# A change to a kernel

A Trainium2 kernel in raw Bass. Each change is traced through the code before it is run; then its result is given, and at the end why.

## The inputs

The reference program's inputs, by name, type and shape:

~~~text
x: float32 [3125, 64]
src: int32 [53125]
dst: int32 [53125]
edge_attr_16: float32 [53125, 16]
L0_gnn_W1: float32 [64, 64]
L0_gnn_b1: float32 [64]
L0_gnn_W2: float32 [64, 64]
L0_gnn_b2: float32 [64]
L0_gnn_gamma: float32 [64]
L0_gnn_beta: float32 [64]
L1_gnn_W1: float32 [64, 256]
L1_gnn_b1: float32 [256]
L1_gnn_W2: float32 [256, 256]
L1_gnn_b2: float32 [256]
L1_gnn_W3: float32 [256, 64]
L1_gnn_b3: float32 [64]
L2_gnn_enc_W: float32 [64, 64]
L2_gnn_enc_b: float32 [64]
L2_gnn_msg_W1: float32 [3, 144, 64]
L2_gnn_msg_b1: float32 [3, 64]
L2_gnn_msg_W2: float32 [3, 64, 64]
L2_gnn_msg_b2: float32 [3, 64]
L2_gnn_gru_Wih: float32 [3, 64, 192]
L2_gnn_gru_Whh: float32 [3, 64, 192]
L2_gnn_gru_bih: float32 [3, 192]
L2_gnn_gru_bhh: float32 [3, 192]
L2_gnn_ro_W1: float32 [64, 64]
L2_gnn_ro_b1: float32 [64]
L2_gnn_ro_W2: float32 [64, 64]
L2_gnn_ro_b2: float32 [64]
L3_gnn_W1: float32 [64, 64]
L3_gnn_a_src1: float32 [64]
L3_gnn_a_dst1: float32 [64]
L3_gnn_b1: float32 [64]
L3_gnn_W2: float32 [64, 64]
L3_gnn_a_src2: float32 [64]
L3_gnn_a_dst2: float32 [64]
L3_gnn_b2: float32 [64]
~~~

## The kernel

This version passes the check below. Parts that the changes do not touch are left out, as marked.

~~~python
from contextlib import ExitStack
import concourse.bass as bass
from concourse import mybir
F32 = mybir.dt.float32
I32 = mybir.dt.int32
I16 = mybir.dt.int16
BF16 = mybir.dt.bfloat16
F8 = mybir.dt.float8e4
ALU = mybir.AluOpType
ACT = mybir.ActivationFunctionType
AX = mybir.AxisListType
P = 128
N, E, D = 3125, 53125, 64
NT = -(-N // P)
NP = NT * P
COLS, GROUPS = 8, 4
SPAN = COLS * GROUPS
L = -(-E // P)
L = -(-L // SPAN) * SPAN
EP = P * L
NG = L // COLS
TRIPS = L // SPAN
RING, QRING, ERING = 8, 4, 4
W = D + 1
WG = D + 2
WX = D + 3
HID = 256
EF = 16
CH = 512
NC = -(-NP // CH)
# ... lines 31 to 33 left out
NLAYER = 3
# ... lines 35 to 71 left out
def arranged(phase):
# ... lines 73 to 76 left out
    table = {"gin": "sqrt", "gat": "exp"}.get(phase[:3])
    left = [(part, name, c) for c in range(NC) for name in names for part in "FW" if part == "W" or is_filled(name)]
    while left:
# ... lines 80 to 97 left out
        if needs != table:
            length, table = length + 1.3, needs
# ... lines 100 to 121 left out
        self.first = next(j for j in range(GROUPS) if hot[j])
# ... lines 123 to 133 left out
class Pass:
# ... lines 135 to 144 left out
    def mixes(self, q):
        return 2 <= self.k < 5 and q == len(TILES) - 1
# ... lines 147 to 150 left out
TILES = [range(0, 7), range(7, 13), range(13, 19), range(19, NT)]
UMAX = 12
HOT, LAST = Hot((3, 3, 3, 3)), Hot((0, 0, 3, 3))
MIXED = 64 + 3 * EF
KEPT = 3
KEEPING = 2
SOURCED = 5
STEP, TOP, PEAK = 4194304.0, 1024.0, 32.0
PASSES = ([Pass(0, HOT, LAST), Pass(1, HOT, LAST)] + [Pass(2 + l, HOT, LAST) for l in range(NLAYER)]
# ... lines 160 to 169 left out
EBANK = 6
# ... lines 171 to 184 left out
class Chain:
    def __init__(self, eng, sem):
        self.eng, self.sem, self.n = eng, sem, 0
    def link(self, ins):
        ins.then_inc(self.sem, 1)
        self.n += 1
        self.eng.wait_ge(self.sem, self.n)
    def mark(self, ins):
        ins.then_inc(self.sem, 1)
        self.n += 1
        return self.n
def build(nc, a, out):
    with ExitStack() as ctx:
# ... lines 198 to 215 left out
        big = sb("big", [P, 8 * NP])
        PLACE = {0: 0, 2: 1, 3: 2, 4: 3, 5: 4, 7: 5, 6: 6, 1: 7}
        FM = [big[:, PLACE[k] * NP:(PLACE[k] + 1) * NP] for k in range(8)]
        spans = sb("spans", [P, NP])
        src_i = sb("src_i", [P, L], I32)
        dst_f = sb("dst_f", [P, L + 1])
# ... lines 222 to 225 left out
        xN = sb("xN", [P, NT, D])
        nodes = sb("nodes", [P, NT * (W + WG)])
        yN = nodes[:, 0:NT * W].rearrange("p (t d) -> p t d", t=NT)
# ... lines 229 to 241 left out
        opener = sb("opener", [P, 6 * W], BF16)
# ... lines 243 to 250 left out
        first = sb("first", [P, NT])
# ... lines 252 to 266 left out
        below = sb("below", [P, 2])
# ... lines 268 to 298 left out
        w_e_parts = sb("w_e_parts", [P, 3, NLAYER * D], BF16)
# ... lines 300 to 310 left out
        gwx = sb("gwx", [D, 2, WX])
        g_a = sb("g_a", [D, 2, 3])
        g_b0, g_b1 = sb("g_b0", [D, 1]), sb("g_b1", [P, D])
        def split_of(way):
            return FM[7].bitcast(BF16)[:, 0:NT * 3 * way.fetched].rearrange("p (t j) -> p t j", t=NT)
# ... lines 316 to 327 left out
        def made_tiles(way, q):
            size, n = UMAX * P, len(way.by_scalar(q))
            first = KEPT * q if way.k == 0 else way.by_scalar(q).start
# ... lines 331 to 342 left out
        zeros = gN.rearrange("p t d -> p (t d)")[:, 0:2 * L]
        dst_i = gN.rearrange("p t d -> p (t d)")[:, 2 * L:3 * L - 14].bitcast(I32)
        dst_tail = ad_e[:].rearrange("p l o -> p (l o)")[:, 0:14].bitcast(I32)
        ps = ctx.enter_context(nc.psum_tensor("ps", [P, 8, 512], F32))
# ... lines 347 to 350 left out
        rows_ready, rows_in, rows_used = sem("rows_ready"), sem("rows_in"), sem("rows_used")
# ... lines 352 to 355 left out
        filled, done_a, done_v = sem("filled"), sem("done_a"), sem("done_v")
        vchain = sem("vchain")
        split_ready, numbered = sem("split_ready"), sem("numbered")
        src_hot_in = [sem(f"src_hot_in{s}") for s in range(2)]
        hot_ready, hot_used = sem("hot_ready"), sem("hot_used")
        hot_kept, hot_fed = ([sem(f"{name}{q}") for q in range(len(TILES))] for name in ("hot_kept", "hot_fed"))
# ... lines 362 to 371 left out
        edge_product, edge_added = sem("edge_product"), sem("edge_added")
# ... lines 373 to 375 left out
        sums_in = [sem(f"sums_in{c}") for c in range(NC)]
# ... lines 377 to 389 left out
        def done(name, c):
            return (done_a if WHO[name] == "A" else done_v), DONE_AT[name, c]
        src_d, dst_d, x_d, ef_d = a["src"], a["dst"], a["x"], a["edge_attr_16"]
# ... lines 393 to 401 stand in the diff
        def chunk_of(table, c):
            return table.rearrange("(t p) d -> p t d", p=P)[:, tiles(c).start:tiles(c).stop]
        def chunk(x, c, width=D):
            return x[:, tiles(c).start:tiles(c).stop, 0:width]
        def rows_of(k, g):
            return ringG[:, slot_of(k, g), 0:COLS * PASSES[k].width]
        def last_row_of(k):
            w = PASSES[k].width
# ... lines 410 to 421 left out
        weight_loads = [
# ... lines 423 to 442 left out
            (g_b0[:], a["L3_gnn_b1"].unsqueeze(1)), (g_b1[:], a["L3_gnn_b2"].partition_broadcast(P)),
# ... lines 444 to 455 left out
        def store(eng, c):
            eng.wait_ge(normed, c + 1)
            if c < NC - 1:
                eng.dma_start(chunk_of(out[0:(NC - 1) * CH], c), chunk(yN, c)).then_inc(out_done, 16)
            else:
                eng.dma_start(out[c * CH:N], yN[0:N - c * CH, NT - 1, 0:D]).then_inc(out_done, 16)
        block = ctx.enter_context(nc.Block())
        @block.sync
        def _(sp):
            sp.dma_start(src_i[:], src_d).then_inc(src_in, 16)
            sp.dma_start(hot_stage, a["hot_src"]).then_inc(hot_src_in, 16)
            sp.dma_start(xN[:], x_d.rearrange("(t p) d -> p t d", p=P)).then_inc(x_in, 16)
            sp.dma_start(dst_i, dst_d[:, 0:L - 14]).then_inc(edges_in, 16)
            sp.dma_start(dst_tail, dst_d[:, L - 14:L]).then_inc(edges_in, 16)
            sp.dma_start(beside_i[1:P, 0:1], dst_d[0:P - 1, L - 1:L]).then_inc(edges_in, 16)
# ... lines 471 to 511 left out
            def trip(k, i, l=None, after_first=None):
# ... lines 513 to 515 left out
                for j in range(GROUPS):
# ... lines 517 to 524 left out
                    if k and i + 2 < TRIPS:
                        feed_piece(k, i + 2, j)
# ... lines 527 to 531 left out
            def feed_piece(k, i, q):
                way, m = PASSES[k], k * TRIPS + i
                if i == 0:
                    sp.wait_ge(bank_done, BANKS_BEFORE[k])
                elif q < len(TILES) - 1:
                    sp.wait_ge(hot_used, (len(TILES) - 1) * (m - 1) + q + 1)
                else:
                    sp.wait_ge(bank_done, BANKS_BEFORE[k] + i * way.banks)
                sp.dma_start(fed_tiles(way, q), kept[q][i * P:(i + 1) * P, (way.fed(q).start - TILES[q].start) * UMAX * P // 2:
                                                                 (way.fed(q).stop - TILES[q].start) * UMAX * P // 2]
                             ).then_inc(hot_fed[q], 16)
            def feed_unit(k, i):
                for q in range(len(TILES)):
                    feed_piece(k, i, q)
# ... lines 546 to 552 left out
            def store_features(n):
                sp.wait_ge(ef_split, n + 1)
                for k, (x, _) in enumerate(COMBOS):
# ... lines 556 to 564 left out
            sp.dma_start(first_d[0:NP].rearrange("(t p) o -> p (t o)", p=P), first[:]).then_inc(first_out, 16)
            sp.dma_start(first_d[NP:NP + 1], tail[P - 1:P, 1:2]).then_inc(first_out, 16)
            def load_first():
                sp.wait_ge(first_out, 32)
                sp.dma_start(nxt[:], first_d[1:NP + 1].rearrange("(t p) o -> p (t o)", p=P)).then_inc(first_in, 16)
                row = first_d.rearrange("n o -> (n o)")
                sp.dma_start(FM[1], row[0:NP].partition_broadcast(P)).then_inc(first_in, 16)
                sp.dma_start(FM[6], row[1:NP + 1].partition_broadcast(P)).then_inc(first_in, 16)
# ... lines 573 to 576 left out
            for k, (_, y) in enumerate(COMBOS):
                sp.dma_start(w_e_mix[k * EF:(k + 1) * EF], w_e_parts[k * EF:(k + 1) * EF, y]).then_inc(w_e_in, 16)
            next_sources(1)
            for c in range(NC):
# ... lines 581 to 587 stand in the diff
            for i in range(TRIPS):
                trip(1, i)
                if i < 8:
# ... lines 591 to 594 left out
            for l in range(NLAYER):
                next_sources(2 + l)
                for g in range(ERING):
                    load_edges(l, g)
                for c in range(NC):
# ... lines 600 to 612 stand in the diff
                load_hot_edges(l, 1)
# ... lines 614 to 624 stand in the diff
                for i in range(TRIPS):
                    trip(5 + l, i)
            for c in range(0, NC, 2):
                store(sp, c)
            sp.wait_ge(out_done, 16 * NC)
        @block.gpsimd
        def _(pool):
            def made(ins, n):
                ins.then_inc(consts_made, 1)
                pool.wait_ge(consts_made, n)
            def gather(out_ap, table, index):
                return pool.indirect_dma_start(out=out_ap, out_offset=None, in_=table,
                                               in_offset=bass.IndirectOffsetOnAxis(ap=index, axis=0))
            def scatter(table, index, in_ap):
                return pool.indirect_dma_start(out=table, out_offset=bass.IndirectOffsetOnAxis(ap=index, axis=0),
                                               in_=in_ap, in_offset=None, bounds_check=EP - 1, oob_is_err=False)
            def gather_group(k, g):
                way, s, j = PASSES[k], slot_of(k, g), g % GROUPS
                table = x_d if k == 0 else tab[k][:, :]
# ... lines 644 to 646 left out
                for u in range(way.unit(g // GROUPS).cold(j)):
                    c = g * COLS + u
                    gather(ringG[:, s, u * way.width:(u + 1) * way.width], table, src_i[:, c:c + 1]
                           ).then_inc(gathered[s], 16)
            def gather_pass(k):
                if k:
                    pool.wait_ge(table_out, 16 * NC * k)
                for g in range(NG):
                    gather_group(k, g)
            def gather_sums(k):
# ... lines 657 to 659 left out
                for c in range(NC):
# ... lines 661 to 667 left out
            made(pool.iota(tail_i[:], pattern=[[1, 2]], base=L - 1, channel_multiplier=L), 5)
            made(pool.iota(row_i[:], pattern=[[1, 1]], base=0, channel_multiplier=1), 6)
            made(pool.iota(FM[1].bitcast(I32), pattern=[[1, NP]], base=0, channel_multiplier=0), 7)
# ... lines 671 to 677 left out
            for l in range(NLAYER):
# ... lines 679 to 682 left out
                pool.wait_ge(qtable_out, 16 * NC * (l + 1))
# ... lines 684 to 686 left out
            for l in range(2):
# ... lines 688 to 693 left out
                pool.wait_ge(adtab_out, 16 * NC * (l + 1))
# ... lines 695 to 698 left out
        def _(act):
            def evict(k, i, banks=None):
# ... lines 701 to 704 left out
                if i == 0 and 2 <= k < 5 and banks.start == 0:
                    act.wait_ge(q_scattered, 16 * NT * (k - 1))
                    act.wait_ge(qtable_out, 16 * NC * (k - 1))
                    act.wait_ge(table_out, 16 * NC * k)
# ... lines 709 to 715 left out
            def keep_piece(k, i, q):
                way = PASSES[k]
                size, first = UMAX * P // 2, way.by_scalar(q).start - TILES[q].start
                act.wait_ge(lent_ready, len(TILES) * (k * TRIPS + i) + q + 1)
                act.dma_start(kept[q][i * P:(i + 1) * P, first * size:(first + len(way.by_scalar(q))) * size],
                              made_tiles(way, q)).then_inc(hot_kept[q], 16)
            def make_lent(k, i, q):
# ... lines 723 to 727 left out
                if k < KEEPING and i:
                    act.wait_ge(hot_kept[q], 16 * (k * TRIPS + i))
                if i == 0:
                    if q == 0 and k == 0:
                        act.wait_ge(numbered, 1)
                    elif q == 0:
                        act.wait_ge(bank_done, BANKS_BEFORE[k])
                        if k >= 2:
                            act.wait_ge(*done(f"pq{k - 2}", NC - 1))
# ... lines 737 to 740 left out
                for t in way.by_scalar(q):
                    ins = nc.scalar.activation(needed(way, hot_of(way)[t]), needed(way, src_hot[m % 2]),
                                               ACT.Abs_reciprocal_sqrt, bias=node_minus[:, t:t + 1], scale=STEP, saturate=False)
                ins.then_inc(lent_ready, 1)
            def zero_starts(g):
                act.dma_start(q_g[:, g * ZERO_W:(g + 1) * ZERO_W], zeros[:, 0:ZERO_W]).then_inc(zeros_out, 16)
            def clip(l, g):
                act.wait_ge(edge_summed, l * NG + g + 1)
                nc.scalar.activation(rows_of(2 + l, g), rows_of(2 + l, g), ACT.Relu).then_inc(clipped, 1)
# ... lines 750 to 789 left out
            def drain(out_ap, in_ap, fn, bias=0.0):
                return nc.scalar.activation(out_ap, in_ap, fn, bias=bias)
            def run_wave(phase, work):
                for name, c in wave(phase):
                    if WHO[name] == "A":
                        if is_filled(name):
                            act.wait_ge(*FILL(name, c))
                        work[name](c, cols(c)).then_inc(done_a, 1)
            def bank(c, lo=0, hi=D):
                n = cols(c)
                return ps[lo:hi, c, 0:n.stop - n.start]
            def turn_to(array, rows=D):
                return lambda c, n: drain(array[0:rows, n], bank(c, 0, rows), ACT.Copy)
            def deviation(out_ap, squares):
                return nc.scalar.activation(out_ap, squares, ACT.Sqrt, bias=eps[:], scale=1.0 / D)
            def std(prev):
                def go(c, n):
                    act.wait_ge(*done(prev, c))
                    t = tiles(c)
                    return deviation(rstd[:, t.start:t.stop], stat[:, t.start:t.stop])
                return go
# ... lines 811 to 817 left out
            def attention_table(c, n):
# ... lines 819 to 833 left out
            for q in range(len(TILES)):
                act.wait_ge(hot_kept[q], 16 * TRIPS)
# ... lines 836 to 842 left out
            for l in range(2):
                nc.scalar.copy(gwx[:, l, 0:1], ps[0:D, 6, 4 * l:4 * l + 1])
                ins = nc.scalar.copy(gwx[:, l, W:WX], ps[0:D, 6, 4 * l + 1:4 * l + 3])
            ins.then_inc(prep_drained, 1)
            nc.scalar.activation(bn[:, 3:4], eps[0:D], ACT.Sqrt)
            run_wave("gin0", {
                "l0_T": turn_to(FM[0]),
                "l0_w1": lambda c, n: drain(FM[1][0:D, n], bank(c), ACT.Relu, c0[:, 0:1]),
                "l0_w2": lambda c, n: drain(FM[2][0:D, n], bank(c), ACT.Identity, c0[:, 1:2])})
# ... lines 852 to 854 left out
            run_wave("gin0_end", {
                "l0_bn": lambda c, n: nc.scalar.activation(FM[1][0:D, n], FM[2][0:D, n], ACT.Relu, bias=bn[:, 7:8],
                                                           scale=bn[:, 5:6]),
                "l0_square": square("l0_back"), "l0_std": std("l0_spread")})
            act_pass(1)
            for q in range(len(TILES)):
                act.wait_ge(hot_kept[q], 16 * TRIPS * KEEPING)
            run_wave("gin1", {
                "l1_T": turn_to(FM[0]),
                "l1_w1a": lambda c, n: drain(FM[1][:, n], bank(c, 0, P), ACT.Relu, c1[:, 0:1]),
                "l1_w1b": lambda c, n: drain(FM[2][:, n], bank(c, 0, P), ACT.Relu, c1[:, 1:2]),
                "l1_w2a": lambda c, n: drain(FM[3][:, n], bank(c, 0, P), ACT.Relu, c1[:, 2:3]),
                "l1_w2b": lambda c, n: drain(FM[4][:, n], bank(c, 0, P), ACT.Relu, c1[:, 3:4]),
                "l1_std": std("l1_back"), "l2_T": turn_to(FM[1])})
            for l in range(NLAYER):
                act_pass(2 + l)
                if l == 0:
                    run_wave("enc", {"enc": lambda c, n: drain(STATE[:, n], bank(c, D, P), ACT.Identity, enc_b[D:P])})
                def gates(c, n, l=l):
                    drain(FM[4][D:P, n], bank(c), ACT.Sigmoid, b_z[0:D, l, 0:1])
                    return drain(FM[3][D:P, n], bank(c, D, P), ACT.Sigmoid, b_r[D:P, l, 0:1])
                def new_value(c, n, l=l):
                    act.wait_ge(*done(f"cell{l}", c))
                    return drain(FM[5][D:P, n], FM[5][D:P, n], ACT.Tanh, b_n[D:P, l, 0:1])
                run_wave(f"gru{l}", {
# ... lines 880 to 886 stand in the diff
                nc.scalar.activation(tail_max[:, 1:2], tail_max[:, 1:2], ACT.Exp).then_inc(tail_scale, 1)
                def node_weights(c, n, l=l):
                    act.wait_ge(*done(f"gtop{l}", c))
                    t = tiles(c)
                    drain(gap3[:, t.start:t.stop], gap3[:, t.start:t.stop], ACT.Exp).then_inc(node_weighted, 1)
                    act.wait_ge(node_weighted, l * NC + c + 1)
                    for x in t:
                        nc.scalar.activation(yN[:, x, 0:D], yN[:, x, 0:D], ACT.Copy, scale=gap3[:, x, 2:3])
                    for j, x in enumerate(t):
                        ins = nc.scalar.activation(before_part[:, x, :], ps[:, c, j * P:j * P + W], ACT.Copy,
                                                   scale=gap3[:, x, 1:2])
# ... lines 898 to 904 stand in the diff
                store(act, c)
        @block.vector
        def _(v):
# ... lines 908 to 915 left out
            def run_wave(phase, work):
                for name, c in wave(phase):
                    if WHO[name] == "V":
                        work[name](c).then_inc(done_v, 1)
                        v.wait_ge(*done(name, c))
            def split_rows(split, rest, table, w):
                link(v.tensor_scalar(split[:, :, 0:w], table, PEAK, None, ALU.mult))
# ... lines 923 to 938 stand in the diff
            def start_piece(i, q):
                if q == 0:
                    v.wait_ge(src_hot_in[i % 2], 16 * (i // 2 + 1))
                if i and q < len(TILES) - 1:
                    v.wait_ge(hot_used, (len(TILES) - 1) * (i - 1) + q + 1)
                elif i:
                    v.wait_ge(bank_done, i * PASSES[0].banks)
            def make_tile(i, q, x):
                way = PASSES[0]
                if x < len(way.by_vector(q)):
                    t = way.by_vector(q)[x]
                    ins = v.tensor_scalar(hot_of(way)[t], src_hot[i % 2], node_f[:, t:t + 1],
                                          1.0 / PEAK, ALU.is_equal, ALU.mult)
                    if x == len(way.by_vector(q)) - 1:
                        ins.then_inc(hot_ready, 1)
# ... lines 954 to 963 left out
            def take_products(k, i):
                way, unit, first_g = PASSES[k], PASSES[k].unit(i), i * GROUPS
# ... lines 966 to 969 left out
                if stores_before(k, first_g):
                    for s in range(s0 + unit.first, s0 + GROUPS):
# ... lines 972 to 986 left out
            def before_of(k, g):
                w = PASSES[k].width
                return zero_row[:, 0:w] if g == 0 else rows_of(k, g - 1)[:, (COLS - 1) * w:]
            def pooled_trip(k, i, beside=None):
                ahead = i + 2 if k == 0 and i + 2 < TRIPS else None
                for j in range(GROUPS):
# ... lines 993 to 998 left out
                    for u in range(COLS):
# ... lines 1000 to 1004 left out
                        ins = running(k, g, u, rows, before_of(k, g))
                        if u < COLS - 1:
                            row_done = chain.mark(ins)
                        else:
                            ins.then_inc(summed, 1)
# ... lines 1010 to 1016 left out
            def message_trip(l, i):
                k = 2 + l
                for j in range(GROUPS):
# ... lines 1020 to 1036 left out
                    for x in range(COLS + AHEAD):
# ... lines 1038 to 1048 left out
                        ins = running(k, g, u, rows, before_of(k, g))
                        if u < COLS - 1:
                            row_done = chain.mark(ins)
                        else:
                            ins.then_inc(summed, 1)
# ... lines 1054 to 1056 left out
            def attend_trip(l, i):
                k = 5 + l
                for j in range(GROUPS):
# ... lines 1060 to 1075 left out
                    for u in range(COLS):
# ... lines 1077 to 1081 left out
                        ins = v.scalar_tensor_tensor(rows[:, u, 1:WG], before, expo[:, g % 2, 0, u:u + 1],
# ... lines 1083 to 1086 left out
                        else:
                            ins.then_inc(summed, 1)
# ... lines 1089 to 1113 left out
            def onto_x(name):
                def go(c):
                    v.wait_ge(*FILL(name, c))
# ... lines 1117 to 1126 left out
            def node_sums(name, k, extra):
                def go(c):
                    v.wait_ge(sums_in[c], 16 * len(tiles(c)) * (k + 1))
                    v.wait_ge(*FILL(name, c))
                    link(v.tensor_tensor(chunk(yN, c), chunk(gN, c), banked(c), ALU.add))
                    return extra(c)
                return go
            def add_x(c):
                return v.tensor_tensor(chunk(yN, c), chunk(yN, c), chunk(xN, c), ALU.add)
            def message_table(l):
                def go(c):
                    v.wait_ge(*FILL(f"pq{l}", c))
# ... lines 1139 to 1143 left out
            link(v.memset(opener[:], 0.0))
# ... lines 1145 to 1158 left out
            split_table(0, xN[:])
            make_unit(0)
            v.wait_ge(edges_in, 6 * 16)
            link(v.tensor_copy(dst_f[:, 0:L - 14], dst_i))
            link(v.tensor_copy(dst_f[:, L - 14:L], dst_tail))
            link(v.tensor_copy(dst_f[:, L:L + 1], row_i[:]))
# ... lines 1165 to 1167 left out
            link(v.tensor_tensor(same[:, 0:1], dst_f[:, 0:1], beside[:, 0:1], ALU.is_equal))
            link(v.tensor_tensor(same[:, 1:L], dst_f[:, 1:L], dst_f[:, 0:L - 1], ALU.is_equal))
# ... lines 1170 to 1174 left out
            link(v.tensor_copy(below[:, 0:1], dst_f[:, 0:1]))
            link(v.memset(below[0:1, 0:1], -1.0))
            link(v.tensor_scalar(tmp[:, 0:1], beside[:, 1:2], 0.0, BIG, ALU.is_lt, ALU.mult))
# ... lines 1178 to 1187 stand in the diff
            link(v.tensor_tensor(flag[:, 2:3], dst_f[:, 0:1], dst_f[:, L - 1:L], ALU.is_equal))
            link(v.tensor_tensor(flag[:, 3:4], flag[:, 0:1], flag[:, 1:2], ALU.mult))
            link(v.tensor_tensor(flag[:, 3:4], flag[:, 3:4], flag[:, 2:3], ALU.mult))
            v.tensor_scalar(flag[:, 4:5], flag[:, 3:4], BIG, -BIG, ALU.mult, ALU.add).then_inc(pens_ready, 1)
            def count_row(t):
                v.wait_ge(rows_in, t + 1)
                link(v.tensor_scalar(running_max[:, 1:L + 1], ps[:, 6 + t % 2, 0:L], node_f[:, t:t + 1], 0.0, ALU.is_lt,
                                     ALU.add, accum_out=count[:, t:t + 1]))
                v.tensor_copy(edge_row[:, t:t + 1], ps[:, 6 + t % 2, L:L + 1]).then_inc(rows_used, 1)
# ... lines 1197 to 1201 left out
            v.scalar_tensor_tensor(first[:], edge_row[:], float(L), count[:], ALU.mult, ALU.add
# ... lines 1203 to 1210 left out
            link(v.tensor_copy(gwx[:, :, 1:W], gw[:]))
# ... lines 1212 to 1214 left out
            mean_out(gwx[:, 1:2, 1:W])
# ... lines 1216 to 1218 left out
            link(v.tensor_copy(w_e_parts[:, 0], w_e[:]))
            link(v.tensor_tensor(w_e[:], w_e[:], w_e_parts[:, 0], ALU.subtract))
            link(v.tensor_copy(w_e_parts[:, 1], w_e[:]))
            v.tensor_tensor(w_e_parts[:, 2], w_e[:], w_e_parts[:, 1], ALU.subtract).then_inc(w_e_split, 1)
            pooled_trip(0, 10)
            v.wait_ge(first_in, 48)
            link(v.tensor_tensor(has[:], nxt[:], first[:], ALU.is_gt))
            link(v.tensor_tensor(deg[:], nxt[:], first[:], ALU.subtract))
# ... lines 1227 to 1232 left out
            link(v.tensor_tensor(tmp[:], tmp[:], first[:], ALU.add))
# ... lines 1234 to 1236 left out
            v.scalar_tensor_tensor(spans[:], FM[6], tail[:, 1:2], FM[1], ALU.is_gt, ALU.mult).then_inc(prep_done, 1)
            pooled_trip(0, 12)
            def first_sums(c):
                if c:
                    mean_out(chunk(xN, c - 1))
# ... lines 1242 to 1257 left out
            v.tensor_tensor(bn[:, 7:8], c0[:, 3:4], bn[:, 6:7], ALU.subtract).then_inc(bn_scale_ready, 1)
            run_wave("gin0_end", {"l0_back": onto_x("l0_back"), "l0_spread": squared("l0"), "l0_norm": norm("l0", xN)})
            split_table(1, xN[:])
            for i in range(TRIPS):
                pooled_trip(1, i)
                if i < 8:
# ... lines 1264 to 1270 left out
                    v.tensor_tensor(ef_parts[:, 2], raw, ef_parts[:, 1], ALU.subtract).then_inc(ef_split, 1)
            v.wait_ge(table_out, 16 * NC)
            run_wave("gin1", {"l1_carry": node_sums("l1_carry", 1, add_x), "l1_back": back("l1_back", b13[:]),
                              "l1_norm": norm("l1", xN), "pq0": message_table(0), "split0": split_chunk})
            for l in range(NLAYER):
# ... lines 1276 to 1286 left out
                def cell(c, l=l):
                    v.wait_ge(*FILL(f"cell{l}", c))
# ... lines 1289 to 1303 left out
            for l in range(2):
                k = 5 + l
                v.wait_ge(*done(f"gh{l}", NC - 1))
# ... lines 1307 to 1360 left out
            for c in range(NC):
                t = tiles(c)
                v.tensor_tensor(chunk(yN, c), chunk(yN, c), wide(rstd[:, t.start:t.stop]), ALU.mult).then_inc(normed, 1)
        @block.tensor
        def _(pe):
            pe.wait_ge(consts_made, 7)
            def run_wave(phase, work):
                names = [name for name, _ in PHASES[phase]]
                for name, c in products(phase):
                    k = names.index(name)
                    if k:
                        pe.wait_ge(*done(names[k - 1], c))
                    work[name](c).then_inc(filled, 1)
            def carries(tails, width=D):
                def go(c):
                    for j, t in enumerate(tiles(c)):
                        mm = pe.matmul(ps[:, c, j * P:j * P + width], spans[:, t * P:(t + 1) * P], tails,
                                       start=True, stop=True)
                    return mm
                return go
            def turn(source, width=D):
                def go(c):
                    for j, t in enumerate(tiles(c)):
                        mm = pe.transpose(ps[0:width, c, j * P:(j + 1) * P], source[:, t, 0:width], ident[:])
                    return mm
                return go
            def open_sums(l):
                for c in range(NC):
                    n = cols(c)
                    pe.matmul(ps[0:W, c, 0:n.stop - n.start], last_row_wide(2 + l), spans[:, n], start=True, stop=False)
            def gathered_turned(l):
                def go(c):
                    pe.wait_ge(sums_in[c], 16 * len(tiles(c)) * (3 + l))
                    for j, t in enumerate(tiles(c)):
                        mm = pe.matmul(ps[0:W, c, j * P:(j + 1) * P], gN[:, t, 0:W], ident[:], start=False,
                                       stop=(t == tiles(c).stop - 1))
                    return mm
                return go
            def last_layer(c):
                for j, t in enumerate(tiles(c)):
                    for x in range(2):
                        mm = pe.matmul(ps[:, c, j * P:j * P + D], FM[3 + x][:, t * P:(t + 1) * P], w13[:, x, :],
                                       start=(x == 0), stop=(x == 1))
                return mm
            def product(pairs, rows=D):
                def go(c):
                    n = cols(c)
                    for q, (wt, x) in enumerate(pairs):
                        mm = pe.matmul(ps[0:rows, c, 0:n.stop - n.start], wt, x[:, n], start=(q == 0),
                                       stop=(q == len(pairs) - 1))
                    return mm
                return go
            def node_product(x, wt, width):
                def go(c):
                    for j, t in enumerate(tiles(c)):
                        mm = pe.matmul(ps[:, c, j * P:j * P + width], x[:, t * P:(t + 1) * P], wt, start=True,
                                       stop=True)
                    return mm
                return go
            def settle():
                pe.sem_inc(unit_open, 1)
            def fetch_piece(k, at, q, first=False, last=False):
# ... lines 1423 to 1428 stand in the diff
                    pe.wait_ge(hot_fed[q], at(16, (k - 1) * TRIPS * 16 + 16))
                if way.by_scalar(q):
                    pe.wait_ge(lent_ready, at(len(TILES), k * TRIPS * len(TILES) + q + 1))
                if way.mixes(q):
# ... lines 1433 to 1438 left out
                for some in banks:
                    for t in TILES[q]:
                        for u in range(2 * some.start, min(unit.u, 2 * some.stop)):
# ... lines 1442 to 1444 left out
                            if opens and not first:
                                pe.wait_ge(evicted, at(way.banks, OPEN + BANKS_BEFORE[k] - way.banks + b + 1))
                                settle()
                            wide, rows = opens and pair, MIXED if way.mixes(q) and t == NT - 1 else P
                            mm = pe.matmul(ps[:, b, 0:2 * n] if wide else ps[:, b, to:to + n],
                                           hot[t][0:rows, u * P:(u + 1) * P], opener[:, 0:2 * n] if wide else split[0:rows, t],
                                           start=opens, stop=bool(t == NT - 1 and closes))
                            if t == NT - 1 and closes:
                                mm.then_inc(bank_done, 1)
                if q < len(TILES) - 1:
                    mm.then_inc(hot_used, 1)
            def trip_of(i):
                return lambda times, plus: i * times + plus
            def fetch_unit(k, at, first=False, last=False):
                for q in range(len(TILES)):
                    fetch_piece(k, at, q, first, last)
            def edge_products(l, s, bank, loaded, added, columns):
# ... lines 1462 to 1464 left out
                for u in range(columns):
                    mm = pe.matmul(ps[:, EBANK + bank, u * D:(u + 1) * D], ringE[:, s, u * P:(u + 1) * P],
                                   w_e_mix[:, l * D:(l + 1) * D], start=True, stop=True)
                mm.then_inc(edge_product, 1)
            def message_pass(l):
                k, loads = 2 + l, l * (NG // ERING)
                way = PASSES[k]
# ... lines 1472 to 1485 left out
                for q in range(len(TILES)):
                    fetch_piece(k, trip_of(TRIPS - 1), q, last=True)
# ... lines 1488 to 1494 stand in the diff
            pe.wait_ge(rows_ready, 1)
# ... lines 1496 to 1505 stand in the diff
                    row_product(n * GROUPS + q)
            for t in range(COUNT_TRIPS * GROUPS, NT):
# ... lines 1508 to 1517 left out
            for l in range(2):
                mm = pe.transpose(ps[0:D, 7, (1 + l) * D:(2 + l) * D], gw[:, l, :], ident[0:D, 0:D])
            mm.then_inc(prep_filled, 1)
# ... lines 1521 to 1530 left out
            pe.wait_ge(prep_drained, 5)
            pe.wait_ge(summed, NG)
# ... lines 1533 to 1539 stand in the diff
            fetch_unit(1, trip_of(TRIPS - 1), last=True)
            pe.wait_ge(summed, 2 * NG)
            run_wave("gin1", {
                "l1_carry": carries(last_row_of(1)), "l1_T": turn(yN),
                "l1_w1a": product([(w11[:, 0:P], FM[0][0:D])], P), "l1_w1b": product([(w11[:, P:HID], FM[0][0:D])], P),
                "l1_w2a": product([(w12[:, 0, 0:P], FM[1]), (w12[:, 1, 0:P], FM[2])], P),
                "l1_w2b": product([(w12[:, 0, P:HID], FM[1]), (w12[:, 1, P:HID], FM[2])], P),
                "l1_back": last_layer, "l2_T": turn(xN), "pq0": node_product(FM[1][0:D], ew_pq[:], 2 * D)})
# ... lines 1548 to 1554 stand in the diff
                pe.wait_ge(summed, (3 + l) * NG)
                if l == 0:
                    run_wave("enc", {"enc": product([(enc_w[:], FM[1][0:D])], P)})
                    pe.wait_ge(*done("enc", NC - 1))
                open_sums(l)
                pe.wait_ge(deg_ready, l + 1)
# ... lines 1561 to 1573 stand in the diff
                fetch_unit(k, trip_of(TRIPS - 1), last=True)
                pe.wait_ge(maxima_ready, l + 1)
                pe.transpose(ps[0:1, 7, 0:P], running_max[:, L:L + 1], ident[:]).then_inc(maxima_turned, 1)
                pe.wait_ge(carries_ready, l + 1)
                pe.transpose(ps[:, 7, 0:1], car_row[:, 1, :], ones[0:1, :]).then_inc(carries_turned, 1)
                pe.wait_ge(tails_ready, l + 1)
# ... lines 1580 to 1586 stand in the diff
    import concourse.bacc as bacc
    from concourse.bass_utils import run_bass_kernel_spmd as run
    nc = bacc.Bacc("TRN2", target_bir_lowering=False, num_devices=1)
    arrays = {k: np.ascontiguousarray(v) for k, v in inputs.items() if k not in _LAID_OUT}
    x, src, dst, ef = (np.asarray(inputs[k]) for k in _LAID_OUT)
    arrays["x"] = np.concatenate([x, np.zeros((NP - N, D), x.dtype)])
    arrays["src"] = np.concatenate([src, np.zeros(EP - E, src.dtype)]).reshape(P, L)
    arrays["dst"] = np.concatenate([dst, np.full(EP - E, N, dst.dtype)]).reshape(P, L)
# ... lines 1595 to 1597 left out
    padded = np.concatenate([ef, np.zeros((EP - E, EF), ef.dtype)]).reshape(P, L, EF)
    arrays["edge_attr_16"] = np.ascontiguousarray(padded.transpose(2, 1, 0)).reshape(EF, L * P)
# ... lines 1600 to 1605 left out
~~~

## The check

Each version is built for the chip and then run in the instruction-level simulator with its race detector on. The run must end, and the outputs must be finite and agree with the reference within bounds. A version can fail by a data race, a semaphore race, a deadlock, NaN or inf, wrong values, a read of memory that it has not written, or a refusal by the build. The simulator fills memory that was never written with NaN and refuses most reads of bytes that still belong to an earlier tile. The race detector takes semaphore waits and drains, with what follows from them, as order. Queue order serves between TensorE's matmuls and transposes, except in the row-tile case below; on another engine it does not order a compute instruction's write after an earlier compute instruction's read, whatever the distance. It also counts as data races, when nothing orders them, two engines on one PSUM bank and 32-partition quadrant, reads included; two matmuls from different row tiles of one tiling mode into one bank and quadrant; and two Pool instructions in which different Q7 cores both read or both write the same 16 partitions, the cores being counted from each operand's start partition. A wait on an engine's compute instruction covers its earlier compute instructions. Most reads of SBUF or PSUM bytes last written under another tensor's name are refused, padding included.

## Change 1, to the kernel above

~~~diff
--- before.py
+++ after.py
@@ -393,9 +393,6 @@
         FILL = lambda name, c: (filled, FILLED_AT[name, c])
         STATE = FM[1][D:P]
         pq = FM[6].rearrange("p (t d) -> p t d", t=NT)
-        upto, marks = (FM[1].bitcast(BF16)[:, x * NP:(x + 1) * NP] for x in range(2))
-        dst_at = (3 * KEPT + KEPT + 2 * (NT - 4 * KEPT)) * UMAX * P // 4
-        dst_parts = big[:, dst_at:dst_at + L + 1].bitcast(BF16).rearrange("p (x n) -> p x n", x=2)
         turned = FM[2][:, 0:3 * D]
         enc_wide = FM[2][:, 3 * D:3 * D + P]
         before_part = FM[7][:, 0:NT * W].rearrange("p (t d) -> p t d", d=W)
@@ -581,7 +578,7 @@
                 sp.wait_ge(*done("l0_norm", c))
                 sp.dma_start(chunk_of(tab[1], c), chunk(xN, c)).then_inc(table_out, 16)
             feed_unit(1, 0)
-            sp.wait_ge(split_ready, 2)
+            sp.wait_ge(split_ready, len(TILES) * 2)
             load_features(0)
             load_features(1)
             feed_unit(1, 1)
@@ -600,13 +597,17 @@
                     sp.wait_ge(*done(f"pq{l}", c))
                     sp.dma_start(chunk_of(tab[2 + l], c), chunk(pq, c)).then_inc(table_out, 16)
                     sp.dma_start(chunk_of(qtab[l], c), chunk(pq, c, 2 * D)[:, :, D:]).then_inc(qtable_out, 16)
-                if l == 0:
-                    for q in range(len(TILES)):
-                        sp.wait_ge(hot_kept[q], 16 * TRIPS * KEEPING)
+                    if c == NC - 3:
+                        sp.wait_ge(*FILL(f"agg{l - 1}" if l else "l1_w2b", NC - 1))
+                        for q in range(2):
+                            sp.wait_ge(hot_kept[q], 16 * TRIPS * KEEPING)
+                            feed_piece(2 + l, 0, q)
                 load_hot_edges(l, 0)
-                feed_unit(2 + l, 0)
+                for q in range(2, len(TILES)):
+                    sp.wait_ge(hot_kept[q], 16 * TRIPS * KEEPING)
+                    feed_piece(2 + l, 0, q)
                 sp.wait_ge(q_scattered, 16 * NT * (l + 1))
-                sp.wait_ge(split_ready, 3 + l)
+                sp.wait_ge(split_ready, len(TILES) * (3 + l))
                 for g in range(QRING):
                     load_starts(l, g)
                 feed_unit(2 + l, 1)
@@ -614,11 +615,19 @@
                 for i in range(TRIPS):
                     trip(2 + l, i, l)
             for l in range(2):
+                if l:
+                    feed_unit(5 + l, 0)
                 for c in range(NC):
                     sp.wait_ge(*done(f"gh{l}", c))
                     sp.dma_start(chunk_of(tab[5 + l], c), chunk(gN, c, WG)).then_inc(table_out, 16)
                     sp.dma_start(chunk_of(adtab[l], c), chunk(adN, c, 2)).then_inc(adtab_out, 16)
-                feed_unit(5 + l, 0)
+                    if l == 0 and c == NC - 4:
+                        sp.wait_ge(*FILL("agg2", NC - 1))
+                        feed_piece(5, 0, 0)
+                    if l == 0 and c == NC - 2:
+                        sp.wait_ge(*FILL("l2_back", NC - 1))
+                        for q in range(1, len(TILES)):
+                            feed_piece(5, 0, q)
                 sp.wait_ge(ad_scattered, 16 * NT * (l + 1))
                 sp.dma_start(ad_e[:].rearrange("p l o -> p (l o)"), ad_g).then_inc(ad_in, 16)
                 feed_unit(5 + l, 1)
@@ -880,7 +889,7 @@
                     f"T{l}": turn_to(FM[0], W), f"agg{l}": lambda c, n: drain(FM[1][0:D, n], bank(c), ACT.Copy),
                     f"rz{l}": gates, f"tanh{l}": new_value,
                     "ro1": lambda c, n: drain(FM[2][0:W, n], bank(c, 0, W), ACT.Relu, c_ro[:, 0:1]),
-                    "l2_std": std("l2_back"), "gT0": turn_to(FM[0]), "gh0": attention_table})
+                    "l2_std": std("l2_back"), "gT0": turn_to(FM[4]), "gh0": attention_table})
             for l in range(2):
                 act_pass(5 + l)
                 act.wait_ge(tail_gap, l + 1)
@@ -898,7 +907,7 @@
                     return ins
                 run_wave(f"gat{l}", {
                     f"gexp{l}": node_weights, "l3_square": square("gmix1"),
-                    "gT1": lambda c, n: drain(FM[0][0:D, n], bank(c), ACT.Relu, g_b0[:]), "gh1": attention_table})
+                    "gT1": lambda c, n: drain(FM[4][0:D, n], bank(c), ACT.Relu, g_b0[:]), "gh1": attention_table})
             act.wait_ge(spread_ready, 1)
             deviation(rstd[:], stat[:]).then_inc(spread_done, 1)
             for c in range(1, NC, 2):
@@ -923,16 +932,27 @@
                 link(v.scalar_tensor_tensor(rest, table, PEAK, split[:, :, 0:w], ALU.mult, ALU.subtract))
                 link(v.tensor_copy(split[:, :, w:2 * w], rest))
                 return v.tensor_tensor(split[:, :, 2 * w:], rest, split[:, :, w:2 * w], ALU.subtract)
+            def mixed_weights(k):
+                return v.tensor_copy(split_of(PASSES[k])[64:MIXED, NT - 1].rearrange("p (y d) -> p y d", d=D),
+                                     w_e_parts[64:MIXED, :, (k - 2) * D:(k - 1) * D])
             def split_table(k, table):
-                way = PASSES[k]
+                way, parts = PASSES[k], len(TILES)
                 w, split, rest = way.fetched, split_of(way), rest_of(way)
-                if k != 2:
-                    link(split_rows(split, rest, table, w))
-                if way.mixes(len(TILES) - 1):
-                    link(v.tensor_copy(split[64:MIXED, NT - 1].rearrange("p (y d) -> p y d", d=D),
-                                       w_e_parts[64:MIXED, :, (k - 2) * D:(k - 1) * D]))
-                v.tensor_copy(opener[:, 0:3 * w], split[:, 0]).then_inc(split_ready, 1)
-                v.wait_ge(split_ready, k + 1)
+                if k == 2:
+                    link(mixed_weights(k))
+                    v.tensor_copy(opener[:, 0:3 * w], split[:, 0]).then_inc(split_ready, parts)
+                else:
+                    for q, t in enumerate(TILES):
+                        t = slice(t.start, t.stop)
+                        ins = split_rows(split[:, t], rest[:, t], table[:, t], w)
+                        if way.mixes(q):
+                            link(ins)
+                            ins = mixed_weights(k)
+                        if q == 0:
+                            link(ins)
+                            ins = v.tensor_copy(opener[:, 0:3 * w], split[:, 0])
+                        ins.then_inc(split_ready, 1)
+                v.wait_ge(split_ready, parts * (k + 1))
             def split_chunk(c):
                 way, t = PASSES[2], slice(tiles(c).start, tiles(c).stop)
                 return split_rows(split_of(way)[:, t], rest_of(way)[:, t], chunk(pq, c), way.width)
@@ -1178,10 +1198,8 @@
             link(v.tensor_tensor(below[:, 1:2], beside[:, 1:2], tmp[:, 0:1], ALU.add))
             link(v.tensor_scalar(spans[:], FM[6], below[:, 0:1], None, ALU.is_gt))
             pooled_trip(0, 2)
-            link(v.tensor_scalar(upto, FM[6], below[:, 1:2], None, ALU.is_gt))
-            link(v.tensor_copy(dst_parts[:, 0], dst_f[:]))
-            link(v.tensor_tensor(dst_parts[:, 1], dst_f[:], dst_parts[:, 0], ALU.subtract))
-            v.tensor_tensor(marks, spans[:], upto, ALU.subtract).then_inc(rows_ready, 1)
+            link(v.tensor_scalar(FM[1], FM[6], below[:, 1:2], None, ALU.is_gt))
+            v.tensor_tensor(spans[:], spans[:], FM[1], ALU.subtract).then_inc(rows_ready, 1)
             pooled_trip(0, 3)
             link(v.tensor_tensor(flag[:, 0:1], beside[:, 0:1], dst_f[:, 0:1], ALU.is_equal))
             link(v.tensor_tensor(flag[:, 1:2], beside[:, 1:2], dst_f[:, L - 1:L], ALU.is_equal))
@@ -1423,6 +1441,8 @@
                 way, unit = PASSES[k], PASSES[k].last if last else PASSES[k].most
                 split, n = split_of(way), 3 * way.fetched
                 hot = [tile[:, unit.skip * P:] for tile in hot_of(way)]
+                if first:
+                    pe.wait_ge(split_ready, len(TILES) * k + q + 1)
                 if way.by_vector(q):
                     pe.wait_ge(hot_ready, at(len(TILES), q + 1))
                 if way.fed(q):
@@ -1488,7 +1508,6 @@
                     single(NG - GROUPS - 2 + q)
                 for g in range(NG - 2, NG):
                     single(g)
-            pe.wait_ge(split_ready, 1)
             fetch_unit(0, trip_of(0), True)
             with pe.Fori(1, COUNT_FROM + 1) as i:
                 fetch_unit(0, trip_of(i))
@@ -1496,10 +1515,8 @@
             def row_product(t):
                 if t >= 2:
                     pe.wait_ge(rows_used, t - 1)
-                for x in range(2):
-                    mm = pe.matmul(ps[:, 6 + t % 2, 0:L + 1], marks[:, t * P:(t + 1) * P], dst_parts[:, x], start=(x == 0),
-                                   stop=(x == 1))
-                mm.then_inc(rows_in, 1)
+                pe.matmul(ps[:, 6 + t % 2, 0:L + 1], spans[:, t * P:(t + 1) * P], dst_f[:], start=True, stop=True
+                          ).then_inc(rows_in, 1)
             for n in range(COUNT_TRIPS):
                 for q in range(len(TILES)):
                     fetch_piece(0, trip_of(COUNT_FROM + 1 + n), q)
@@ -1533,7 +1550,6 @@
             run_wave("gin0", {"l0_carry": carries(last_row_of(0)), "l0_T": turn(yN),
                               "l0_w1": product([(w01[:], FM[0][0:D])]), "l0_w2": product([(w02[:], FM[1][0:D])])})
             run_wave("gin0_end", {"l0_back": node_product(FM[1][0:D], centre[:], D)})
-            pe.wait_ge(split_ready, 2)
             fetch_unit(1, trip_of(0), True)
             with pe.Fori(1, TRIPS - 1) as i:
                 fetch_unit(1, trip_of(i))
@@ -1548,7 +1564,6 @@
             for c in range(NC):
                 pe.wait_ge(*done("pq0", c))
             for l in range(NLAYER):
-                pe.wait_ge(split_ready, 3 + l)
                 if l == 0:
                     pe.wait_ge(w_e_in, 16 * len(COMBOS))
                 message_pass(l)
@@ -1561,13 +1576,12 @@
                 work = {f"T{l}": gathered_turned(l), f"agg{l}": product([(w_m2[:, l, :], FM[0][0:W])]),
                         f"rz{l}": product([(w_rz[:, l, :], FM[1])], P), f"cell{l}": product([(w_n[:, l, :], FM[1])], P),
                         "ro1": product([(ro1[D:P], STATE)], W), "l2_back": node_product(FM[2][0:W], ro2[:], D),
-                        "gT0": turn(xN), "gh0": node_product(FM[0][0:D], gwx[:, 0, :], WX)}
+                        "gT0": turn(xN), "gh0": node_product(FM[4][0:D], gwx[:, 0, :], WX)}
                 if l < NLAYER - 1:
                     work[f"pq{l + 1}"] = node_product(STATE, w_pq[D:P, l + 1, :], 2 * D)
                 run_wave(f"gru{l}", work)
             for l in range(2):
                 k = 5 + l
-                pe.wait_ge(split_ready, k + 1)
                 fetch_unit(k, trip_of(0), True)
                 with pe.Fori(1, TRIPS - 1) as i:
                     fetch_unit(k, trip_of(i))
@@ -1580,7 +1594,7 @@
                 for c in range(NC):
                     mm = carries(tails[:], W + 2)(c)
                 mm.then_inc(carried, 1)
-                run_wave(f"gat{l}", {"gT1": turn(yN), "gh1": node_product(FM[0][0:D], gwx[:, 1, :], WX)})
+                run_wave(f"gat{l}", {"gT1": turn(yN), "gh1": node_product(FM[4][0:D], gwx[:, 1, :], WX)})
 _LAID_OUT = ("x", "src", "dst", "edge_attr_16")
 def kernel(**inputs):
     import numpy as np
~~~

### Trace

1. The hunks, in order.
- `upto`, `marks`, `dst_at` and `dst_parts` go (bf16 views of FM[1] and of `big`).
- SP: the `split_ready` targets become `len(TILES)*2` and `len(TILES)*(3+l)`.
- SP, passes 2 to 4: pieces 0 and 1 of unit 0 are fed inside the chunk loop at c == NC-3, pieces 2 and 3 after `load_hot_edges(l, 0)`.
- SP, passes 5 and 6: `feed_unit(6, 0)` precedes the chunk loop. For pass 5, piece 0 comes at c == NC-4 and the others at c == NC-2.
- ACT and PE: `gT0`, `gT1`, `gh0`, `gh1` use FM[4] instead of FM[0].
- Vector: `split_table` runs per tile group with one increment each. k == 2 adds `parts` at once.
- Vector: FM[1] and `spans` hold the fp32 row masks.
- PE: `fetch_piece` waits `split_ready` when `first`, and the whole-pass waits go. `row_product` becomes one fp32 matmul.

2. Constants. NT = 25, NP = 3200, L = 416, TRIPS = 13, NC = 7, four TILES groups (0-6, 7-12, 13-18, 19-24). One hot tile is UMAX*P = 1536 one-byte elements, hence 384 fp32 columns of `big` (the removed `dst_at` uses the same unit). With `first = by_scalar(q).start` for k > 0, the tiles appear to lie by index: 25*384 = 9600 columns, exactly places 0, 1, 2, meaning FM[0] (0-3199), FM[2] (3200-6399), FM[3] (6400-9599). The body of `made_tiles` is not printed, so this layout is inferred. FM[4] starts at 9600.

3. Row masks. `link(v.tensor_scalar(FM[1], FM[6], below[:, 1:2], ...))`, then `v.tensor_tensor(spans[:], spans[:], FM[1], ALU.subtract)` gives the same 0/1 mask as before. Both inputs are linked, and FM[1] was already wholly occupied by the two bf16 halves. Does PE still read `spans` when it is rewritten? `count_row(t)` waits `rows_in >= t+1` for each t, and `first` is computed from all the counts. `first_d`, `first_in` and finally `scalar_tensor_tensor(spans[:], FM[6], ...)` follow that. PE has finished the last `row_product` by then.

4. Operands of `row_product`. lhsT is `spans[:, t*P:(t+1)*P]`, [128,128] fp32; rhs is `dst_f[:]`, [128,417] fp32. The output of 417 fp32 columns fits one 2 KiB bank (512). `dst_f` column 416 is the row number, written by a linked copy before `rows_ready`. Values up to 3125 times 0/1 are exact. PE now reads `dst_f` itself, not a copy. The printed users between (`same`, `below[:, 0:1]`, `flag[:, 0:3]`) only read it. No printed line rewrites it, though lines 1197 to 1201 are left out. t >= 2 waits `rows_used`, so banks 6 and 7 alternate as before.

5. `split_ready` counting. Pass 0 contributes 1, 2, 3, 4; pass 1 up to 8; pass 2 adds 4 at once, 12; passes 3, 4, 5, 6 reach 16, 20, 24, 28. PE waits `len(TILES)*k+q+1`: pass 0 q=0 waits 1; pass 3 q=2 waits 15; pass 6 q=3 waits 28. The vector's `parts*(k+1)` gives 4, 12, 28, and SP's 8 and 12+4l agree. An increment of 4 on a compute instruction: the Trainium skill names 1 as the compute increment but 16 for DMA as a must. The printed code shows no compute instruction incrementing by more than one, so a small risk of a build rule remains.

6. Does each piece see its data? In group q=0 the last split instruction is linked, then the opener copy carries the increment. Its wait therefore covers `split[:, 0:7]` and `opener`. In q=1 and q=2 the last `tensor_tensor` carries it, with the earlier ones linked. For k = 3 and 4, q = 3, `link(ins)` orders the full rows before `mixed_weights` overwrites partitions 64-111 of tile 24, and the increment is on the latter. An unlinked tail of group q is followed by group q+1 on disjoint tiles of `split` and `rest`, so no hazard arises between neighbours.

7. The waits that were removed. `pe.wait_ge(split_ready, 3 + l)` before `message_pass` leaves only the test inside `fetch_piece`. The start of `message_pass` is left out. Since a non-first opening waits `evicted` of an earlier unit, trip 0 likely passes `first=True`. The wait also told PE that the vector had finished its reads of the wave's PSUM banks; `4k+1` is incremented after those same reads in Vector's order, and a wait on one instruction covers earlier ones. Bank reuse is still ordered.

8. Pass 2, early feed. At c = 4 SP waits `FILL("l1_w2b", 6)`. Pieces 0 and 1 write within columns 0-4991: FM[0] and FM[2] columns 0-1791. FM[0] is read by `l1_w1a/b`, FM[2] by `l1_w2a/b`, and PE runs matmuls in program order, so the last `l1_w2b` has all those reads behind it. ACT's writes of FM[2] precede through PE's `done` waits. `hot_kept[q]` is awaited before each read of `kept[q]`.

9. `load_hot_edges(0, 0)` now precedes SP's waits on `hot_kept[2]` and `[3]`. Could it overwrite a tile still being saved? ACT waits all four at `16 * TRIPS * KEEPING` before `run_wave("gin1")`, and `done("pq0", 6)` descends from ACT's `l2_T`. That orders it.

10. Passes 3 and 4. SP waits `FILL(agg{l-1}, 6)`: FM[0] has had its last reader. FM[2] chunks 0-3 (columns below 1792) belong to chunks whose `pq` is done at c = 4, so even a scratch use in the unprinted part of `cell` would be finished there. FM[3] (`gates`) is touched only by pieces 2 and 3, after `pq` of chunk 6.

11. Pass 5. Piece 0 writes 0-2687, inside FM[0], after `FILL("agg2", 6)`. The old `gT0` target would have collided, but it is now FM[4]. Pieces 1-3 wait `FILL("l2_back", 6)`: `l2_back` is the last reader of FM[2], and it follows `ro1` of chunk 6, which follows the `cell` work that consumed FM[3]. FM[4][0:64] of `gT0` is beside z in FM[4][64:128], on other partitions. `gh0` reads K = 64 on partitions 0-63 with `gwx`, also on 0-63.

12. Pass 6. `feed_unit(6, 0)` waits `bank_done >= BANKS_BEFORE[6]`, so pass 5's hot tiles are consumed and no older `hot_fed[q]` DMA is in flight. The printed gat0 work uses FM[4], FM[7], `yN` and banks, never FM[0], FM[2] or FM[3]. The vector body (lines 1307 to 1360) is left out, so scratch use there cannot be excluded.

13. Deadlock? SP's new waits name PE fills (`l1_w2b`, `agg`, `l2_back` of chunk 6) whose inputs come from PE, ACT, Vector and sums gathered before the wave. None needs the table DMAs that SP has yet to issue for later chunks. `feed_unit(6, 0)` needs only pass 5 complete, and its trips are all issued. No cycle appears.

14. Weighing. No printed line yields a fault. The riskiest new accesses are the early feeds over FM[0], FM[2] and FM[3]: they are closed by the `FILL(...)` waits, by the move to FM[4] and by `bank_done`. The remaining doubt is a data race in unprinted scratch use, then the increment by 4. The forecast is a pass.

Verdict before the run: it passes the check (chance of passing: 77 in 100).

### Result

The version failed with a data race.

~~~text
PsumBankConflict: PSUM bank conflict (core 0): DVE READ(ps) and the earlier PE WRITE(ps) both use PSUM bank 6, partitions 0-31, and nothing orders them: the earlier instruction is PE instruction #11921 and engine DVE is only synchronized with PE instructions through #11916.
Prior Instruction I-34732 :  PE Matmult out=[dt.float32@ps_set+3328:[[4096, 128], [1, 64]]] in=[dt.bfloat16@w_e_mix_set+64:[[192, 128], [1, 64]], dt.bfloat16@edge_side_set+4608:[[8192, 128], [1, 128]]] start_tensor_calc=True stop_tensor_calc=True tile_size=(128, 128) tile_position=(0, 0)  update:S[edge_product]++1
Current Instruction I-19868 : DVE TensorTensor wait:S[filled]>=140 out=[dt.float32@big_set+22272:[[25600, 128], [1, 128]]] in=[dt.float32@ps_set+3072:[[4096, 128], [1, 128]], dt.float32@b_pq_set+128:[[384, 128], [1, 128]]] op=AluOpType.add  update:S[done_v]++1
~~~

## Trying a fix

The current DVE instruction, waiting filled>=140, adds `ps_set+3072` (6*512, bank 6) and `b_pq_set+128` into `big_set+22272` (19200 + 24*128, tile 24 of FM[6]): the `pq1` work of chunk 6. The prior PE Matmult reads `w_e_mix_set+64`, hence l = 1, and writes `ps_set+3328`, column 4 of an edge product in bank 6 = EBANK. The change deleted `pe.wait_ge(split_ready, 3 + l)` before `message_pass(l)`. The new wait is inside `fetch_piece`, and likely edge products in the left-out head of `message_pass` precede it. Pass 2 keeps its `pq0` waits; `pq1` and `pq2` have none, so l = 2 has the same slip. PE must await `pq{l}` of chunk NC-1 before `message_pass(l)`. Waiting there guards bank 6 without waiting for `split_table`; passes 5 and 6 open with `fetch_unit` and need nothing.

~~~diff
--- before.py
+++ after.py
@@ -1567,4 +1567,5 @@
                 if l == 0:
                     pe.wait_ge(w_e_in, 16 * len(COMBOS))
+                pe.wait_ge(*done(f"pq{l}", NC - 1))
                 message_pass(l)
                 pe.wait_ge(summed, (3 + l) * NG)
~~~

The wait puts the bank 6 read of `pq1` and `pq2` before the next edge products; earlier users of that bank precede `pq{l}` through the wave's waits. Fetches into the other banks still wait for `split_ready`, which follows the wave. The producer needs only fills already issued by PE, so no deadlock is expected. The risk left is a second race hidden so far, in the early feeds of passes 3 to 6 over scratch used by left-out lines. Chance of passing: 82 in 100.

The patched version passed the check.

The pass confirms that the wait on `pq{l}` of chunk NC - 1 orders the bank 6 reads before the edge products; the patched version was not run on a chip. It cures the fault. PE gives up starting those products before that read, and for l = 0 the wait repeats one already made. The early feeds and the split by tile groups stay. The head of `message_pass` is left out, but the message finds no order between the edge product and the read, so no `split_ready` wait of pass 3 came before that product. No run tested the l = 2 wait alone.

## Why change 1 failed

Two engines on one PSUM bank and 32-partition quadrant need an order between them, by the check and by the Trainium skill's page "PSUM — Partial Sum Buffer". Before the change, the target 4 for l = 1 was reached only after Vector's `pq1` reads.

A chip would be exposed (not run). That page makes a TensorE write beside a VectorE read there a `PSUM_COLLISION` with wrong data. In addition u = 0 and 1 overwrite columns 0-127, where `pq1` may still be unread.

The trace in hindsight. Step 7 went wrong. It saw that the wait "also told PE that the vector had finished its reads of the wave's PSUM banks", then closed with "Bank reuse is still ordered". That took the `4k+1` wait in `fetch_piece` to precede every PE write of `message_pass`. `edge_products` is another writer: `pe.matmul(ps[:, EBANK + bank, ...], ..., start=True, stop=True)`, with no `split_ready` wait printed in it. `node_product` writes `ps[:, c, ...]`, so chunk 6 shares a bank with it, and the step should have stayed open for l = 1 and l = 2.

Step 5 raised the increment of 4 as a build risk. The patched version keeps `.then_inc(split_ready, parts)` and passes the check, so neither the build nor the simulator objects. That settles nothing for the chip. Step 14 ranked the early feeds as riskiest and left bank 6 out; its "No printed line yields a fault" passed over the deleted wait.

To carry over. When a wait before a whole pass is moved into one helper, list everything in that pass that the wait guarded. For each PSUM bank, find the wait, or what follows from one, that still orders the pass's accesses after the previous wave's last access by another engine, in every loop trip and not only l = 0.
